# A change to a kernel

A Trainium2 kernel in Tile for eight cores. Each change is traced through the code before it is run; then its result is given, and at the end why.

## The inputs

From the reference program:

~~~python
kernel_name = 'mk_flamingo_gated_d2_seqx_r8_4fc3f5'
~~~

The reference program's inputs, by name, type and shape, before any split over the cores:

~~~text
x: bfloat16 [16, 128, 128]
ctx_1024: bfloat16 [16, 120, 128]
g_xattn: bfloat16 [2]
g_ffn: bfloat16 [2]
L0_xattn_Wq: bfloat16 [128, 128]
L0_xattn_bq: bfloat16 [128]
L0_xattn_Wk: bfloat16 [128, 128]
L0_xattn_bk: bfloat16 [128]
L0_xattn_Wv: bfloat16 [128, 128]
L0_xattn_bv: bfloat16 [128]
L0_xattn_Wo: bfloat16 [128, 128]
L0_xattn_bo: bfloat16 [128]
L0_ffn_norm_scale: bfloat16 [128]
L0_ffn_wg: bfloat16 [128, 16]
L0_ffn_bg: bfloat16 [16]
L0_ffn_w1: bfloat16 [16, 128, 256]
L0_ffn_b1: bfloat16 [16, 256]
L0_ffn_w2: bfloat16 [16, 128, 128]
L0_ffn_b2: bfloat16 [16, 128]
L1_xattn_Wq: bfloat16 [128, 128]
L1_xattn_bq: bfloat16 [128]
L1_xattn_Wk: bfloat16 [128, 128]
L1_xattn_bk: bfloat16 [128]
L1_xattn_Wv: bfloat16 [128, 128]
L1_xattn_bv: bfloat16 [128]
L1_ffn_W_exp: bfloat16 [128, 512]
L1_ffn_b_exp: bfloat16 [512]
L1_ffn_up_weights: bfloat16 [9, 256, 2, 2]
L1_ffn_up_bias: bfloat16 [512]
L1_ffn_down_weights: bfloat16 [9, 256, 2, 2]
L1_ffn_W_con: bfloat16 [512, 128]
L1_ffn_b_con: bfloat16 [128]
L1_ffn_down_bias: bfloat16 [128]
~~~

## The kernel

This version passes the check below.

~~~python
import math
import numpy as np
import ml_dtypes
import concourse.bass as bass
from concourse import mybir
ACTF = mybir.ActivationFunctionType
ALU = mybir.AluOpType
AX = mybir.AxisListType
F32 = mybir.dt.float32
BF16 = mybir.dt.bfloat16
CORES = ("core_a", "core_b", "hbm")
S, M, D, E = 128, 120, 128, 16
EPS = 1e-5
BIG = 3.0e38
def input_shard_spec():
    return {"x": (CORES, None, None), "ctx_1024": (CORES, None, None)}
C_ID = 0
C_MASK = 128
C_EROW = 132
C_N = 136
def _consts():
    c = np.zeros((128, C_N), np.float32)
    p = np.arange(128)
    c[p, C_ID + p] = 1
    for i in range(4):
        c[:, C_MASK + i] = (p % 32) // 8 == i
        c[:, C_EROW + i] = p % 32 == i
    return c.astype(ml_dtypes.bfloat16)
def _sel():
    z = np.zeros((128, 18, 128), np.float32)
    p = np.arange(128)
    for k in range(7):
        lo = 2 ** k
        n, c = p // (2 * lo), p // lo % 2
        if k < 4:
            z[n[c == 0], 2 * k, p[c == 0]] = 1
            z[n[c == 1], 2 * k + 1, p[c == 1]] = 1
        else:
            z[c * 2 ** (6 - k) + n, 4 + k, p] = 1
        z[2 * (p % lo) + c, 11 + k, p] = 1
    return z.reshape(128, 18 * 128).astype(ml_dtypes.bfloat16)
def kernel(tc, ins, outs):
    nc = tc.nc
    out = outs[0]
    cst = nc.inline_tensor(_consts(), name="ctab")
    csel = nc.inline_tensor(_sel(), name="ctab2")
    kclamp = 1.702 * 7.0 / (1.0 + math.exp(-1.702 * 7.0))
    with (
        tc.manual_schedule(),
        tc.tile_pool(name="w", bufs=1) as w,
        tc.tile_pool(name="a", bufs=1) as a,
        tc.tile_pool(name="ps", bufs=1, space=bass.MemoryType.PSUM) as ps,
    ):
        def prep(shape=(128, 512), dt=F32, tag="prep"):
            return ps.tile(list(shape), dt, name=tag, bufs=2 if tag in ("big0", "big1") else 1)
        def small(b, shape=(128, 512), dt=F32):
            return ps.tile(list(shape), dt, name=f"small{b}", bufs=1)
        def big(b, shape=(128, 512)):
            return ps.tile(list(shape), F32, name=f"big{b}", bufs=2)
        def sb(b, shape, dt, name, bufs=1):
            return a.tile(list(shape), dt, name=f"{name}_{b}", bufs=bufs)
        def tile(name, shape, dt=BF16):
            return w.tile(list(shape), dt, name=name)
        def load(t, src, eng=nc.sync):
            eng.dma_start(out=t, in_=src)
        row = lambda n: ins[n].rearrange("(r d) -> r d", d=128)
        colv = lambda n: ins[n].rearrange("(r p) -> p r", p=128)
        x_in = tile("x_in", [128, 2, 128])
        ct = tile("ct", [128, C_N])
        wk, wq, wv, wo = [tile(n, [128, 128]) for n in ("wk", "wq", "wv", "wo")]
        ctx = tile("ctx", [128, 2, 128])
        cols = tile("cols", [128, 14])
        brow = tile("brow", [1, 3, 128])
        gat = tile("gat", [128, 4])
        wg = tile("wg", [128, 16])
        bg = tile("bg", [128, 16])
        w1 = tile("w1", [128, E, 256])
        w2 = tile("w2", [128, E, 128])
        b2 = tile("b2", [16, 128])
        zs = tile("zs", [128, 18, 128])
        ut = tile("ut", [64, 16 * 127])
        dt_ = tile("dt_", [128, 1016])
        uv = tile("uv", [128, 2, 2, 4])
        dv = tile("dv", [128, 2, 2, 4])
        wexp = tile("wexp", [128, 512])
        wcon = tile("wcon", [128, 4, 128])
        wq1, wk1, wv1 = [tile(n, [128, 128]) for n in ("wq1", "wk1", "wv1")]
        brow2 = tile("brow2", [2, 128])
        upw = ins["L1_ffn_up_weights"].rearrange("k q a b -> k (q a b)")
        dnw = ins["L1_ffn_down_weights"].rearrange("k q a b -> k (q a b)")
        uoff = [16 * (2 ** k - 1) for k in range(7)]
        doff = [sum(2 ** (9 - q) for q in range(k)) for k in range(7)]
        w1d = ins["L0_ffn_w1"].rearrange("e h d -> h e d")
        ones = tile("ones", [128, 128])
        nc.vector.memset(ones[:], 1.0)
        hot = tile("hot", [128, 512])
        nc.gpsimd.memset(hot[:], 1.0)
        def heat(n, cols=512, tag="spare"):
            heater = prep((128, 512), F32, tag)
            for _ in range(n):
                nc.tensor.matmul(heater[:, 0:cols], hot[:, 0:128], hot[:, 0:cols], start=True, stop=True)
        load(x_in[:], ins["x"].rearrange("b s d -> s b d"))
        load(ct[:], cst[:, :])
        load(wk[:], ins["L0_xattn_Wk"][:, :])
        load(ctx[:M], ins["ctx_1024"].rearrange("b s d -> s b d"))
        load(wq[:], ins["L0_xattn_Wq"][:, :])
        load(cols[:, 1:2], colv("L0_xattn_bk"))
        load(cols[:, 0:1], colv("L0_xattn_bq"))
        load(wv[:], ins["L0_xattn_Wv"][:, :])
        load(wo[:], ins["L0_xattn_Wo"][:, :])
        load(wk1[:], ins["L1_xattn_Wk"][:, :])
        load(wq1[:], ins["L1_xattn_Wq"][:, :])
        load(cols[:, 4:5], colv("L1_xattn_bk"))
        load(cols[:, 3:4], colv("L1_xattn_bq"))
        load(gat[:, 0:2], ins["g_xattn"].rearrange("(a e) -> a e", a=1).broadcast_to([128, 2]))
        load(gat[:, 2:4], ins["g_ffn"].rearrange("(a e) -> a e", a=1).broadcast_to([128, 2]))
        load(cols[:, 13:14], colv("L0_xattn_bv"))
        load(brow[:, 1], row("L0_xattn_bo"))
        load(wv1[:], ins["L1_xattn_Wv"][:, :])
        load(brow[:, 2], row("L1_xattn_bv"))
        for t in range(2):
            load(uv[:, t], upw[7 + t].rearrange("(n o f) -> o n f", n=2, f=4))
        for t in range(2):
            load(dv[:, t], dnw[7 + t].rearrange("(n o f) -> o n f", n=2, f=4))
        zsd = csel[:, :].rearrange("p (z q) -> p z q", q=128)
        def up_load(k, eng):
            f = 4 * 2 ** k
            nn = 2 ** (6 - k)
            for c in range(2 if k >= 4 else 1):
                load(ut[c * nn:c * nn + nn, uoff[k]:uoff[k] + 4 * f].rearrange("n (j f) -> n j f", j=4)[:, :, 0:f - c],
                     upw[k].rearrange("(j n f) -> n j f", j=4, f=f)[:, :, c:f], eng)
        load(cols[:, 2:3], colv("L0_ffn_norm_scale"))
        b1z = tile("b1z", [128, 256])
        nc.vector.memset(b1z[:], 0.0)
        for c in range(2):
            load(b1z[64 * c:64 * c + 16], ins["L0_ffn_b1"][:, :])
        load(wg[:], ins["L0_ffn_wg"][:, :])
        load(bg[:], ins["L0_ffn_bg"].rearrange("(a e) -> a e", a=1).broadcast_to([128, 16]))
        load(w1[:, 0:4], w1d[:, 0:4])
        load(w1[:, 4:10], w1d[:, 4:10])
        load(zs[0:64, 0:11], zsd[0:64, 0:11])
        for k in (0, 1, 4, 5):
            up_load(k, nc.sync)
        load(w1[:, 10:16], w1d[:, 10:16])
        load(b2[:], ins["L0_ffn_b2"][:, :])
        load(w2[:], ins["L0_ffn_w2"].rearrange("e h d -> h e d"))
        def down_load(k, eng):
            r = 2 ** k
            nn = 2 ** (8 - k)
            load(dt_[0:2 * r, doff[k]:doff[k] + 2 * nn].rearrange("r (n f) -> r n f", n=nn),
                 dnw[k].rearrange("(n r f) -> r n f", n=nn, f=2), eng)
        load(wexp[:], ins["L1_ffn_W_exp"][:, :])
        load(zs[:, 11:18], zsd[:, 11:18])
        for k in range(7):
            down_load(k, nc.sync)
        load(cols[:, 9:13], colv("L1_ffn_b_exp"))
        load(wcon[:], ins["L1_ffn_W_con"].rearrange("(j o) d -> o j d", j=4))
        load(cols[:, 5:9], colv("L1_ffn_up_bias"))
        load(brow2[0:1], row("L1_ffn_b_con"))
        load(brow2[1:2], row("L1_ffn_down_bias"))
        mhalf = tile("mhalf", [128, 2], F32)
        nc.vector.memset(mhalf[:], -0.5)
        epsv = tile("epsv", [128, 2], F32)
        nc.vector.memset(epsv[:, 0:1], EPS)
        nc.vector.memset(epsv[:, 1:2], EPS * EPS / (1.0 + EPS))
        onef = tile("onef", [128, 1], F32)
        nc.vector.memset(onef[:], 1.0)
        warm = tile("warm", [128, 4], F32)
        nc.scalar.activation(warm[:, 0:1], mhalf[:, 0:1], ACTF.Exp)
        negm = [tile(f"negm{b}", [128, 4, 32]) for b in range(2)]
        lpad = [tile(f"lpad{b}", [128, 20], F32) for b in range(2)]
        vaug = [tile(f"vaug{b}", [128, E, 9]) for b in range(2)]
        for b in range(2):
            nc.gpsimd.memset(negm[b][:], 0.0)
            nc.gpsimd.memset(vaug[b][:], 1.0)
            nc.gpsimd.memset(lpad[b][:], BIG)
        for k in (6, 3):
            up_load(k, nc.gpsimd)
        def transpose(outp, in_, k=128):
            nc.tensor.transpose(outp, in_, ct[:k, C_ID:C_ID + k])
        def ln_stats(b, xt, tag, n=1):
            st = sb(b, [128, 6], F32, "st" + tag)
            mv = sb(b, [128, 2], F32, "mv" + tag)
            v = sb(b, [128, n], F32, "v" + tag)
            nc.vector.bn_stats(st[:], xt)
            nc.vector.bn_aggr(mv[:], st[:])
            nc.vector.tensor_tensor(v[:], mv[:, 1:2].broadcast_to([128, n]), epsv[:, 0:n], ALU.add)
            return mv, v
        def rpow(b, v, tag, n=1):
            r = sb(b, [128, n], F32, "r" + tag)
            nc.gpsimd.tensor_tensor(r[:], v[:], mhalf[:, 0:n], ALU.pow)
            return r
        def center(b, xt, mv, r, tag):
            xn = sb(b, [128, 128], BF16, "xn" + tag)
            nc.vector.tensor_scalar(xn[:], xt, mv[:, 0:1], r, op0=ALU.subtract, op1=ALU.mult)
            return xn
        def tsmall(b, t):
            p = small(b, (128, 128), BF16)
            transpose(p[:], t[:])
            return p
        x1, base, x2, x3 = [None] * 2, [None] * 2, [None] * 2, [None] * 2
        wT = tile("wT", [128, 4, 128])
        vec = tile("vec", [128, 3], F32)
        ctxT = tile("ctxT", [128, 2, M])
        kbd = [tile(f"kbd{b}", [128, 4, M]) for b in range(2)]
        tg = tile("tg", [128, 4], F32)
        mask = ct[:, C_MASK:C_MASK + 4].unsqueeze(2).broadcast_to([128, 4, M])
        mv, v, r1, xn1, xnT, qT = [None] * 2, [None] * 2, [None] * 2, [None] * 2, [None] * 2, [None] * 2
        for b in range(2):
            mv[b], v[b] = ln_stats(b, x_in[:, b], "1")
            r1[b] = rpow(b, v[b], "1")
        heat(6, 512)
        pw = prep((128, 128), BF16)
        transpose(pw[:], wk[:])
        nc.vector.tensor_copy(wT[:, 0], pw[:])
        for b in range(2):
            xn1[b] = center(b, x_in[:, b], mv[b], r1[b][:], "1")
        pc = prep((128, 2, 128), BF16, "big1")
        for b in range(2):
            nc.tensor.transpose(pc[:, b, 0:M], ctx[:M, b], ct[:M, C_ID:C_ID + M])
        nc.scalar.copy(ctxT[:], pc[:, :, 0:M])
        p = tsmall(0, xn1[0])
        xnT[0] = sb(0, [128, 128], BF16, "xnT")
        nc.scalar.copy(xnT[0][:], p[:])
        pw = prep((128, 128), BF16)
        transpose(pw[:], wq[:])
        nc.scalar.copy(wT[:, 1], pw[:])
        pk = prep((128, 2, M), F32, "big1")
        nc.tensor.matmul(pk[:], wT[:, 0], ctxT[:], start=True, stop=True)
        p = tsmall(1, xn1[1])
        xnT[1] = sb(1, [128, 128], BF16, "xnT")
        nc.scalar.copy(xnT[1][:], p[:])
        nc.vector.tensor_copy(vec[:, 0:2], cols[:, 0:2])
        nc.vector.scalar_tensor_tensor(kbd[0][:], pk[:, 0].unsqueeze(1).broadcast_to([128, 4, M]), vec[:, 1:2], mask,
                                       op0=ALU.add, op1=ALU.mult)
        kT1 = tile("kT1", [128, M])
        nc.scalar.activation(kT1[:], pk[:, 1], ACTF.Identity, bias=vec[:, 1:2])
        up_load(2, nc.gpsimd)
        nc.gpsimd.tensor_tensor(kbd[1][:], kT1[:].unsqueeze(1).broadcast_to([128, 4, M]), mask, ALU.mult)
        def query_mm(b):
            pq = small(b, (128, 128))
            nc.tensor.matmul(pq[:], wT[:, 1], xnT[b][:], start=True, stop=True)
            return pq
        def query(b, pq):
            qT[b] = sb(b, [128, 128], BF16, "qT")
            nc.vector.tensor_scalar(qT[b][:], pq[:], vec[:, 0:1], 8.0 ** -0.5, op0=ALU.add, op1=ALU.mult)
        def max_mm(b, j, tag):
            rr = slice(32 * j, 32 * j + 32)
            s1 = prep((128, 4, M), F32, tag)
            nc.tensor.matmul(s1[:].rearrange("p i k -> p (i k)"), qT[b][rr], kbd[b][rr].rearrange("p i k -> p (i k)"),
                             start=True, stop=True)
            return s1
        def max_red(b, j, s1):
            nc.vector.tensor_reduce(negm[b][:, j, 0:4], s1[:], axis=AX.X, op=ALU.max, negate=True)
        nT, pT = [None] * 2, [None] * 2
        def max_t(b, eng):
            pn = tsmall(b, negm[b][:].rearrange("p j c -> p (j c)").unsqueeze(1)[:, 0])
            nT[b] = sb(b, [128, 128], BF16, "nT")
            (nc.scalar.copy if eng else nc.vector.tensor_copy)(nT[b][:], pn[:])
            pT[b] = sb(b, [128, 4, 4, 128], BF16, "pT")
        def prob_mm(b, js, tags):
            s2 = [prep((128, 512), F32, t) for t in tags]
            for i in range(4):
                for j, s in zip(js, s2):
                    rr = slice(32 * j, 32 * j + 32)
                    o = s[:M, i * 128:i * 128 + 128]
                    nc.tensor.matmul(o, kbd[b][rr, i], qT[b][rr], start=True, stop=False)
                    nc.tensor.matmul(o, ct[rr, C_EROW + i:C_EROW + i + 1].broadcast_to([32, M]), nT[b][rr],
                                     start=False, stop=True)
            return s2
        def prob_exp(b, j, s):
            nc.scalar.activation(pT[b][:M, j].rearrange("p i q -> p (i q)"), s[:M], ACTF.Exp)
        po = [None] * 2
        def pv_mm(b, hs):
            if hs[0] == 0:
                po[b] = small(b, (128, E, 9))
            for h in hs:
                nc.tensor.matmul(po[b][:, h], pT[b][:M, h // 4, h % 4], vaug[b][:M, h], start=True, stop=True)
        obs = [None] * 2
        def attn_o(b):
            rec = sb(b, [128, E], F32, "rec")
            nc.vector.reciprocal(rec[:], po[b][:, :, 8])
            ob = obs[b] = sb(b, [128, E, 8], BF16, "ob")
            nc.vector.tensor_tensor(ob[:], po[b][:, :, 0:8], rec[:].unsqueeze(2).broadcast_to([128, E, 8]), ALU.mult)
        def attn_w(b, fill):
            pot = attn_w1(b)
            fill()
            return attn_w2(b, pot)
        def attn_w1(b):
            pot = small(b, (128, 128), BF16)
            transpose(pot[:], obs[b][:].rearrange("p h d -> p (h d)"))
            return pot
        def attn_w2(b, pot):
            oT = sb(b, [128, 128], BF16, "oT")
            nc.vector.tensor_copy(oT[:], pot[:])
            px = small(b, (128, 128))
            nc.tensor.matmul(px[:], oT[:], wT[:, 3], start=True, stop=True)
            return px
        def attn_x(b, px):
            x1[b] = tile(f"x1_{b}", [128, 128], F32)
            nc.vector.scalar_tensor_tensor(x1[b][:], px[:], tg[:, 0:1], xr[:, b], op0=ALU.mult, op1=ALU.add)
        ident4 = ct[:, C_ID:C_ID + 128].unsqueeze(1).broadcast_to([128, 4, 128])
        cu = tile("cu", [128, 2, 2, 2, 2])
        cd = tile("cd", [128, 2, 2, 2, 2])
        dgu = tile("dgu", [128, 4, 4, 128])
        dgd = tile("dgd", [128, 4, 4, 128])
        def diag_u(j, eng):
            eng.tensor_tensor(dgu[:, j], ident4,
                              cu[:, j // 2, j % 2].rearrange("p a b -> p (a b)").unsqueeze(2).broadcast_to([128, 4, 128]),
                              ALU.mult)
        def diag_d(i, eng):
            eng.tensor_tensor(dgd[:, i], ident4,
                              cd[:, i // 2, i % 2].rearrange("p a b -> p (a b)").unsqueeze(2).broadcast_to([128, 4, 128]),
                              ALU.mult)
        def coef_up():
            for j1 in range(2):
                for j0 in range(2):
                    nc.gpsimd.tensor_tensor(
                        cu[:, j1, j0],
                        uv[:, 1].rearrange("p i0 (i1 c) -> p c i1 i0", c=2)[:, j1],
                        uv[:, 0].rearrange("p n (i0 c) -> p n c i0", c=2)[:, j1, j0].unsqueeze(1).broadcast_to([128, 2, 2]),
                        ALU.mult)
        fu = [None, None]
        fuo = [8 * (2 ** k - 1) for k in range(7)]
        fus = tile("fus", [128, 1016])
        def sel_up(ks):
            if ks[0] == 0:
                fu[0], fu[1] = bank((128, 504)), bank()
            for k in ks:
                nn, lo = 2 ** (6 - k), 2 ** k
                dst = fu[1][:, 0:512] if k == 6 else fu[0][:, fuo[k]:fuo[k] + 8 * lo]
                if k >= 4:
                    src = ut[0:2 * nn, uoff[k]:uoff[k] + 16 * lo].rearrange("n (j r w c) -> n c j w r", j=4, w=2, c=2)
                    nc.tensor.matmul(dst.rearrange("p (j w r) -> p j w r", j=4, w=2), zs[0:2 * nn, 4 + k], src[:, 0],
                                     start=True, stop=True)
                    continue
                src = ut[0:nn, uoff[k]:uoff[k] + 16 * lo].rearrange("n (j r w c) -> n c j w r", j=4, w=2, c=2)
                for c in range(2):
                    nc.tensor.matmul(dst.rearrange("p (j w r) -> p j w r", j=4, w=2), zs[0:nn, 2 * k + c], src[:, c],
                                     start=(c == 0), stop=(c == 1))
        xn2T = [tile(f"xn2T{b}", [128, 128]) for b in range(2)]
        gT = [tile(f"gT{b}", [16, 128]) for b in range(2)]
        gbc = [tile(f"gbc{b}", [128, E, 128]) for b in range(2)]
        mv2, r2 = [None] * 2, [None] * 2
        b2s = tile("b2s", [16, 128])
        def moe_const():
            nc.vector.tensor_scalar(vec[:, 2:3], cols[:, 2:3], (1.0 + EPS) ** -0.5, None, op0=ALU.mult)
            nc.vector.tensor_scalar(tgs[:], tg[:, 2:3], gscale, None, op0=ALU.mult)
            nc.scalar.activation(b2s[:], b2[:], ACTF.Copy, scale=1.0 / gscale)
            b1o = b1z[64:80, 1:256:2]
            nc.vector.tensor_scalar(b1o, b1o, 1.0, None, op0=ALU.add)
        v2s = [None] * 2
        def ln2_ops(b):
            st = sb(b, [128, 6], F32, "st2")
            mv2[b] = sb(b, [128, 2], F32, "mv2")
            v2 = v2s[b] = sb(b, [128, 2], F32, "v2")
            r2[b] = sb(b, [128, 2], F32, "r2")
            nc.vector.bn_stats(st[:], x1[b][:])
            yield
            nc.vector.bn_aggr(mv2[b][:], st[:])
            yield
            nc.vector.tensor_tensor(v2[:], mv2[b][:, 1:2].broadcast_to([128, 2]), epsv[:], ALU.add)
            nc.gpsimd.tensor_tensor(r2[b][:, 1:2], v2[:, 1:2], mhalf[:, 0:1], ALU.pow)
        def ln2_a(b):
            for _ in ln2_ops(b):
                pass
            return v2s[b]
        def ln2_p(b, v2):
            nc.gpsimd.tensor_tensor(r2[b][:, 0:1], v2[:, 0:1], mhalf[:, 0:1], ALU.pow)
        def ln2_b(b):
            xn = center(b, x1[b][:], mv2[b], r2[b][:, 1:2], "2")
            return tsmall(b, xn)
        def ln2_c(b, p, eng):
            if eng:
                nc.scalar.activation(xn2T[b][:], p[:], ACTF.Copy, scale=vec[:, 2:3])
            else:
                nc.vector.tensor_scalar(xn2T[b][:], p[:], vec[:, 2:3], None, op0=ALU.mult)
        nmx, sel, th = [None] * 2, [None] * 2, [None] * 2
        def router_l(b):
            pl = small(b, (128, 16))
            nc.tensor.matmul(pl[:], xn2T[b][:], wg[:], start=True, stop=True)
            return pl
        mx = [None] * 2
        def router_a(b, pl):
            lp = lpad[b]
            nc.vector.tensor_tensor(lp[:, 0:16], pl[:], bg[:], ALU.add)
            yield
            mx[b] = sb(b, [128, 8], F32, "mx")
            nc.vector.max(mx[b][:], lp[:])
            yield
            nmx[b] = sb(b, [128, 1], F32, "nmx")
            nc.vector.tensor_scalar(nmx[b][:], mx[b][:, 4:5], -0.5, None, op0=ALU.mult)
        def router_s(b):
            lp = lpad[b]
            rep = sb(b, [128, 20], F32, "rep")
            nc.vector.match_replace(rep[:], mx[b][:], lp[:], -BIG)
            sel[b] = sb(b, [128, 16], F32, "sel")
            nc.vector.tensor_tensor(sel[b][:], rep[:, 0:16], lp[:, 0:16], ALU.not_equal)
        def router_t(b):
            th[b] = sb(b, [128, 16], F32, "th")
            nc.scalar.activation(th[b][:], lpad[b][:, 0:16], ACTF.Tanh, bias=nmx[b][:], scale=0.5)
        def router_c(b, pg):
            nc.vector.tensor_copy(gT[b][:], pg[:])
            gscr = nc.dram_tensor(f"gscr{b}", [16, 128], BF16)
            nc.sync.dma_start(out=gscr[:, :], in_=gT[b][:])
            nc.sync.dma_start(out=gbc[b][:], in_=gscr[:, :].rearrange("(a e) t -> a e t", a=1).broadcast_to([128, 16, 128]))
        def ffn_base(b):
            ln2_p(b, v2s[b])
            k = sb(b, [128, 3], F32, "bk")
            nc.gpsimd.tensor_tensor(k[:, 0:1], r2[b][:, 0:1], tg[:, 2:3], ALU.mult)
            nc.gpsimd.tensor_tensor(k[:, 1:2], k[:, 0:1], onef[:], ALU.add)
            nc.gpsimd.tensor_tensor(k[:, 2:3], k[:, 0:1], mv2[b][:, 0:1], ALU.mult)
            base[b] = tile(f"base{b}", [128, 128], F32)
            nc.gpsimd.tensor_scalar(base[b][:], x1[b][:], k[:, 1:2], k[:, 2:3], op0=ALU.mult, op1=ALU.subtract)
        py, vs = [None] * 2, [[None] * 4 for _ in range(2)]
        hs, sas, ubs = {}, {}, {}
        cycle = ["big1", "big1", "spare", "prep", "big0", "big0"]
        turn = [0]
        def bank(shape=(128, 512), dt=F32):
            turn[0] += 1
            return prep(shape, dt, cycle[(turn[0] - 1) % 6])
        def h_bias(b, q):
            hs[b, q] = [bank(), bank()]
            for c, h in enumerate(hs[b, q]):
                o = C_ID + 64 * c + 4 * q
                nc.tensor.matmul(h[:], b1z[64 * c:64 * c + 64, c:256:2],
                                 ct[64 * c:64 * c + 64, o:o + 4].unsqueeze(2).broadcast_to([64, 4, 128]),
                                 start=True, stop=False)
        def h_mm(b, q, c):
            for ei in range(4):
                nc.tensor.matmul(hs[b, q][c][:, ei * 128:ei * 128 + 128], w1[:, 4 * q + ei, c:256:2], xn2T[b][:],
                                 start=False, stop=(ei == 3))
        def h_all(b, q):
            h_bias(b, q)
            for c in range(2):
                h_mm(b, q, c)
        lscale = kclamp / 8.0
        gscale = 1.0 / (1.702 * lscale)
        tgs = tile("tgs", [128, 1], F32)
        def silu(b, q):
            sas[b, q] = sb(b, [128, 2, 512], BF16, "sa", 4)
            nc.scalar.activation(sas[b, q][:, 0], hs[b, q][0][:], ACTF.Silu, scale=1.702)
        def lin(b, q):
            nc.scalar.activation(sas[b, q][:, 1], hs[b, q][1][:], ACTF.Copy, scale=lscale)
        def glu_ops(b, q):
            cl = sb(b, [128, 2, 512], BF16, "cl", 2)
            nc.vector.tensor_scalar(cl[:], sas[b, q][:], -6.0 * lscale, kclamp, op0=ALU.max, op1=ALU.min)
            yield
            yield
            vs[b][q] = sb(b, [128, 512], BF16, "v", 4)
            nc.vector.tensor_tensor(vs[b][q][:], cl[:, 0], cl[:, 1], ALU.mult)
        def glu(b, q):
            for _ in glu_ops(b, q):
                pass
        def moe_y0(b):
            py[b] = small(b, (128, 128))
            nc.tensor.matmul(py[b][:], gT[b][:], b2s[:], start=True, stop=False)
        ss = {}
        def moe_s(b, q, eng=nc.vector):
            ss[b, q] = sb(b, [128, 512], BF16, "s", 4)
            eng.tensor_tensor(ss[b, q][:], vs[b][q][:], gbc[b][:, 4 * q:4 * q + 4].rearrange("p e t -> p (e t)"), ALU.mult)
        def moe_y(b, q, last=False):
            for ei in range(4):
                nc.tensor.matmul(py[b][:], ss[b, q][:, ei * 128:ei * 128 + 128], w2[:, 4 * q + ei],
                                 start=False, stop=(last and ei == 3))
        def moe_x(b):
            x2[b] = tile(f"x2_{b}", [128, 128])
            nc.vector.scalar_tensor_tensor(x2[b][:], py[b][:], tgs[:], base[b][:], op0=ALU.mult, op1=ALU.add)
        gcur = [None]
        def path_up(ks):
            for k in ks:
                lo = 2 ** k
                t = tile(f"g{k}", [128, 4, 2, lo])
                g = fus[:, 0:8].rearrange("p (j l) -> p j l", j=4) if k == 1 else gcur[0]
                nc.gpsimd.tensor_tensor(
                    t[:], fus[:, fuo[k]:fuo[k] + 8 * lo].rearrange("p (j w l) -> p j w l", j=4, w=2),
                    g.unsqueeze(2).broadcast_to([128, 4, 2, lo]), ALU.mult)
                gcur[0] = t[:].rearrange("p j w l -> p j (w l)")
        gbs = [None] * 2
        def router_ops(b):
            dn = sb(b, [128, 16], F32, "dn")
            nc.vector.tensor_scalar(dn[:], th[b][:], -1.0, 1.0, op0=ALU.mult, op1=ALU.add)
            nu = sb(b, [128, 16], F32, "nu")
            nc.vector.scalar_tensor_tensor(nu[:], th[b][:], 1.0, sel[b][:], op0=ALU.add, op1=ALU.mult)
            rd = sb(b, [128, 16], F32, "rd")
            nc.vector.reciprocal(rd[:], dn[:])
            yield
            gs = sb(b, [128, 16], F32, "gs")
            sm = sb(b, [128, 1], F32, "sm")
            nc.vector.scalar_tensor_tensor(gs[:], nu[:], 1.0, rd[:], op0=ALU.mult, op1=ALU.mult, accum_out=sm[:])
            yield
            rs = sb(b, [128, 1], F32, "rs")
            nc.vector.reciprocal(rs[:], sm[:])
            yield
            gbs[b] = sb(b, [128, 16], BF16, "gb")
            nc.vector.tensor_scalar(gbs[b][:], gs[:], rs[:], None, op0=ALU.mult)
        def weave(*gens):
            gens = list(gens)
            while gens:
                for g in list(gens):
                    if next(g, gens) is gens:
                        gens.remove(g)
        def router_b2(b):
            pg = small(b, (16, 128), BF16)
            transpose(pg[:], gbs[b][:])
            return pg
        def h_group(b, q):
            h_all(b, q)
            silu(b, q)
            lin(b, q)
        k1 = tile("k1", [128, 2, M])
        cq = tile("cq", [128, 2, M], F32)
        wqc = tile("wqc", [128, 128])
        wqm = tile("wqm", [128, 1], F32)
        wqj = tile("wqj", [128, 128])
        v1 = tile("v1", [128, 2, 128])
        AT = tile("AT", [128, 128])
        kq = tile("kq", [128, 1], F32)
        kqb = tile("kqb", [128, 1])
        wv1T = tile("wv1T", [128, 128])
        def l1_center():
            nc.scalar.activation(wqj[:], wq1[:], ACTF.Copy, scale=-1.0 / 128, accum_out=wqm[:])
            nc.scalar.activation(wqc[:], wq1[:], ACTF.Identity, bias=wqm[:])
        def l1_kv_a():
            ps_ = small(0, (128, 132))
            pa, pb = ps_[:, 0:128], ps_[:, 128:132]
            nc.tensor.matmul(pa, wk1[:], wqc[:], start=True, stop=True)
            nc.tensor.matmul(pb[:, 0:1], wqc[:], cols[:, 4:5], start=True, stop=True)
            nc.tensor.matmul(pb[:, 1:2], wk1[:], cols[:, 3:4], start=True, stop=True)
            nc.scalar.copy(AT[:], pa)
            nc.scalar.copy(kq[:], pb[:, 0:1])
            nc.scalar.copy(kqb[:], pb[:, 1:2])
        def l1_kv_t():
            pvt = small(1, (128, 128), BF16)
            transpose(pvt[:], wv1[:])
            nc.scalar.copy(wv1T[:], pvt[:])
        def l1_k_mm():
            pk1 = prep((128, 2, 256), F32, "big0")
            nc.tensor.matmul(pk1[:, 0, 0:2 * M], AT[:], ctxT[:].rearrange("p b k -> p (b k)"), start=True, stop=True)
            nc.tensor.matmul(pk1[:, 1, 0:2 * M], kqb[:].broadcast_to([128, 128]),
                             ctxT[:].rearrange("p b k -> p (b k)"), start=True, stop=True)
            nc.scalar.activation(k1[:].rearrange("p b k -> p (b k)"), pk1[:, 0, 0:2 * M], ACTF.Identity, bias=kq[:])
            nc.scalar.copy(cq[:].rearrange("p b k -> p (b k)"), pk1[:, 1, 0:2 * M])
        def l1_v_mm():
            pv1 = prep((128, 2, 128), F32, "big0")
            for b in range(2):
                nc.tensor.matmul(pv1[:M, b], ones[0:1, 0:M], brow[:, 2], start=True, stop=False)
                nc.tensor.matmul(pv1[:M, b], ctxT[:, b], wv1T[:], start=False, stop=True)
            nc.scalar.copy(v1[:M], pv1[:M])
        fds = tile("fds", [128, 1016])
        fdo = [sum(2 ** (9 - q) for q in range(k)) for k in range(7)]
        def sel_down():
            fd = [bank((128, 512)), bank((128, 504))]
            for k in range(7):
                r, nn = 2 ** k, 2 ** (8 - k)
                dst = fd[0][:, 0:512] if k == 0 else fd[1][:, fdo[k] - 512:fdo[k] - 512 + 2 * nn]
                nc.tensor.matmul(dst, zs[0:2 * r, 11 + k], dt_[0:2 * r, doff[k]:doff[k] + 2 * nn], start=True, stop=True)
            return fd
        hcur = [fds[:, fdo[6]:fdo[6] + 8]]
        def path_down(ks):
            for k in ks:
                nn = 2 ** (8 - k)
                t = tile(f"h{k}", [128, nn, 2])
                nc.gpsimd.tensor_tensor(
                    t[:], fds[:, fdo[k]:fdo[k] + 2 * nn].rearrange("p (n c) -> p n c", c=2),
                    hcur[0].unsqueeze(2).broadcast_to([128, nn, 2]), ALU.mult)
                hcur[0] = t[:].rearrange("p n c -> p (n c)")
        def coef_down():
            d7 = dv[:, 0].rearrange("p n (w c) -> p w n c", w=2)
            d8 = dv[:, 1].rearrange("p n (w c) -> p w n c", w=2)
            for i1 in range(2):
                nc.gpsimd.tensor_tensor(cd[:, i1], d7, d8[:, i1].unsqueeze(3).broadcast_to([128, 2, 2, 2]), ALU.mult)
        wup = tile("wup", [128, 4, 128])
        wdn = tile("wdn", [128, 4, 128])
        ubias = tile("ubias", [128, 4])
        wexpT = tile("wexpT", [128, 4, 128])
        PT = tile("PT", [128, 4, 128])
        wc = tile("wc", [128, 4, 128])
        gb_ = tile("gb_", [128, 4], F32)
        pet = [None]
        def fold_up_t_mm():
            pe = pet[0] = bank((128, 4, 128), BF16)
            for j in range(4):
                transpose(pe[:, j], wexp[:, j * 128:j * 128 + 128])
        def fold_up_a():
            pp_ = bank((128, 4, 128))
            pgb = bank((128, 4))
            for j in range(4):
                nc.tensor.matmul(pp_[:, j], gcur[0][:, j], wexpT[:, j], start=True, stop=True)
                nc.tensor.matmul(pgb[:, j:j + 1], gcur[0][:, j], cols[:, 9 + j:10 + j], start=True, stop=True)
            return pp_, pgb
        def fold_up_b(js):
            if js[0] == 0:
                pwu[0] = bank()
            for j in js:
                nc.tensor.matmul(pwu[0][:], PT[:, j], dgu[:, j].rearrange("p i o -> p (i o)"),
                                 start=(j == 0), stop=(j == 3))
        def fold_up_c():
            tb = tile("tb", [128, 4, 4], F32)
            nc.gpsimd.tensor_tensor(tb[:], cu[:].rearrange("p a b c d -> p (c d) (a b)"),
                                    gb_[:].unsqueeze(1).broadcast_to([128, 4, 4]), ALU.mult)
            t1 = tile("tb1", [128, 4, 2], F32)
            nc.gpsimd.tensor_tensor(t1[:], tb[:, :, 0:2], tb[:, :, 2:4], ALU.add)
            t2 = tile("tb2", [128, 4], F32)
            nc.gpsimd.tensor_tensor(t2[:], t1[:, :, 0], t1[:, :, 1], ALU.add)
            nc.gpsimd.tensor_tensor(ubias[:], t2[:], cols[:, 5:9], ALU.add)
        pwc, pwu = [None], [None]
        def fold_down_a(js):
            if js[0] == 0:
                pwc[0] = bank((128, 4, 128))
            for j in js:
                for i in range(4):
                    nc.tensor.matmul(pwc[0][:, j], dgd[:, i, j], wcon[:, i], start=(i == 0), stop=(i == 3))
        def fold_down_b():
            pwd = bank((128, 4, 128))
            h = hcur[0].rearrange("p (j i) -> p j i", j=4)
            for j in range(4):
                nc.tensor.matmul(pwd[:, j], h[:, j], wc[:, j], start=True, stop=True)
            return pwd
        B2 = range(2)
        st3 = [None] * 2
        psc, pr, ssum = [None] * 2, [None] * 2, [None] * 2
        st4 = [None] * 2
        def l1_scores(b, xT):
            psc[b] = small(b, (128, M))
            nc.tensor.matmul(psc[b][:], xT[:], k1[:, b], start=True, stop=True)
        def l1_xT(b, p):
            xT = sb(b, [128, 128], BF16, "xT3")
            nc.vector.tensor_copy(xT[:], p[:])
            return xT
        def l1_stats(b):
            st = sb(b, [128, 6], F32, "st3")
            nc.vector.bn_stats(st[:], x2[b][:])
            yield
            mv = sb(b, [128, 2], F32, "mv3")
            nc.vector.bn_aggr(mv[:], st[:])
            yield
            v = sb(b, [128, 1], F32, "v3")
            nc.vector.tensor_tensor(v[:], mv[:, 1:2], epsv[:, 0:1], ALU.add)
            vs3[b] = v
        vs3 = [None] * 2
        def l1_r(b):
            st3[b] = rpow(b, vs3[b], "3")
        scr, nm1 = [None] * 2, [None] * 2
        def l1_sc(b):
            scr[b] = sb(b, [128, M], F32, "scr")
            nc.vector.scalar_tensor_tensor(scr[b][:], psc[b][:], st3[b][:], cq[:, b], op0=ALU.mult, op1=ALU.add)
            yield
            nm1[b] = sb(b, [128, 1], F32, "nm")
            nc.vector.tensor_reduce(nm1[b][:], scr[b][:], axis=AX.X, op=ALU.max, negate=True)
        def l1_exp(b):
            pr[b] = sb(b, [128, M], BF16, "pr")
            ssum[b] = sb(b, [128, 1], F32, "ssum")
            nc.scalar.activation(pr[b][:], scr[b][:], ACTF.Exp, bias=nm1[b][:], accum_out=ssum[b][:])
        def l1_out_t(b):
            pp = small(b, (128, 128), BF16)
            transpose(pp[:M], pr[b][:])
            return pp
        prT, rg1 = [None] * 2, [None] * 2
        def l1_prT(b, pp):
            prT[b] = sb(b, [128, 128], BF16, "prT")
            nc.vector.tensor_copy(prT[b][:M], pp[:M])
        def l1_rg(b):
            rs = sb(b, [128, 1], F32, "rs1")
            nc.vector.reciprocal(rs[:], ssum[b][:])
            yield
            rg1[b] = sb(b, [128, 1], F32, "rg")
            nc.vector.tensor_scalar(rg1[b][:], rs[:], tg[:, 1:2], None, op0=ALU.mult)
        def l1_out_mm(b):
            pos = small(b, (128, 128))
            nc.tensor.matmul(pos[:], prT[b][:M], v1[:M, b], start=True, stop=True)
            return pos
        mv4, v4 = [None] * 2, [None] * 2
        def l1_x(b, pos):
            x3[b] = tile(f"x3_{b}", [128, 128], F32)
            nc.vector.scalar_tensor_tensor(x3[b][:], pos[:], rg1[b][:], x2[b][:], op0=ALU.mult, op1=ALU.add)
            yield
            st = sb(b, [128, 6], F32, "st4")
            nc.vector.bn_stats(st[:], x3[b][:])
            yield
            mv4[b] = sb(b, [128, 2], F32, "mv4")
            nc.vector.bn_aggr(mv4[b][:], st[:])
            yield
            v4[b] = sb(b, [128, 1], F32, "v4")
            nc.vector.tensor_tensor(v4[b][:], mv4[b][:, 1:2], epsv[:, 0:1], ALU.add)
        def l1_r4(b):
            st4[b] = rpow(b, v4[b], "4")
        every = [tile(f"every{b}", [128, 8, 128]) for b in B2]
        mine = [tile(f"mine{b}", [128, 128]) for b in B2]
        ubT = tile("ubT", [128, 128])
        nc.gpsimd.memset(ubT[:], 0.0)
        ph, gl = [None] * 2, [None] * 2
        def ffn_bias():
            pu = bank((4, 128), BF16)
            transpose(pu[:], ubias[:])
            return pu
        def ffn_up0(b):
            ph[b] = bank()
            nc.tensor.matmul(ph[b][:], ubT[:], ct[:, C_ID:C_ID + 4].unsqueeze(2).broadcast_to([128, 4, 128]),
                             start=True, stop=False)
        def ffn_n(b):
            return center(b, x3[b][:], mv4[b], st4[b][:], "4")
        def ffn_xT(b, p):
            xT = sb(b, [128, 128], BF16, "xT4")
            nc.vector.tensor_copy(xT[:], p[:])
            return xT
        def ffn_up(b, xT):
            for i in range(4):
                nc.tensor.matmul(ph[b][:, i * 128:i * 128 + 128], wup[:, i], xT[:], start=False, stop=(i == 3))
        def ffn_gelu(b):
            gl[b] = sb(b, [128, 4, 128], BF16, "gl")
            nc.scalar.activation(gl[b][:].rearrange("p i t -> p (i t)"), ph[b][:], ACTF.Gelu)
        def ffn_down_mm(b):
            pf = small(b, (128, 128))
            nc.tensor.matmul(pf[:], ones[0:2, 0:128], brow2[:], start=True, stop=False)
            for i in range(4):
                nc.tensor.matmul(pf[:], gl[b][:, i], wdn[:, i], start=False, stop=(i == 3))
            return pf
        def ffn_down_x(b, pf):
            nc.vector.scalar_tensor_tensor(mine[b][:], pf[:], tg[:, 3:4], x3[b][:], op0=ALU.mult, op1=ALU.add)
        pq0 = query_mm(0)
        pq1 = query_mm(1)
        query(0, pq0)
        query(1, pq1)
        heat(2)
        s = {}
        for j, t in enumerate(("big0", "big0", "big1", "big1")):
            s[0, j] = max_mm(0, j, t)
        max_red(0, 0, s[0, 0])
        max_red(0, 1, s[0, 1])
        pw = prep((128, 2, 128), BF16)
        transpose(pw[:, 0], wv[:])
        transpose(pw[:, 1], wo[:])
        nc.scalar.copy(wT[:, 2:4], pw[:])
        heat(2, 512, "small1")
        s[1, 0] = max_mm(1, 0, "big0")
        pv = prep((128, 2, 128), F32)
        for b in range(2):
            nc.tensor.matmul(pv[:M, b], ctxT[:, b], wT[:, 2], start=True, stop=True)
        for b in range(2):
            nc.scalar.copy(vaug[b][:M, :, 0:8], pv[:M, b].rearrange("p (h d) -> p h d", d=8))
        max_red(0, 2, s[0, 2])
        s[1, 1] = max_mm(1, 1, "big0")
        nc.scalar.activation(tg[:], gat[:], ACTF.Tanh)
        pb = prep((128, 128), F32, "spare")
        nc.tensor.matmul(pb[:], cols[:, 13:14].broadcast_to([128, 128]), wT[:, 3], start=True, stop=False)
        nc.tensor.matmul(pb[:], ones[0:1, 0:128], brow[:, 1], start=False, stop=True)
        max_red(0, 3, s[0, 3])
        tgo = tile("tgo", [128, 128], F32)
        xr = tile("xr", [128, 2, 128], F32)
        heat(1, 512, "small1")
        s[1, 2] = max_mm(1, 2, "big1")
        nc.scalar.activation(tgo[:], pb[:], ACTF.Copy, scale=tg[:, 0:1])
        for b in range(2):
            nc.gpsimd.tensor_tensor(xr[:, b], tgo[:], x_in[:, b], ALU.add)
        max_red(1, 0, s[1, 0])
        max_t(0, 1)
        l1_center()
        heat(1, 256, "small1")
        s[1, 3] = max_mm(1, 3, "big1")
        e0 = prob_mm(0, (0, 1), ("spare", "prep"))
        max_red(1, 1, s[1, 1])
        e0 += prob_mm(0, (2, 3), ("big0", "big0"))
        for j in range(2):
            prob_exp(0, j, e0[j])
        l1_kv_a()
        heat(1, 512, "small1")
        max_red(1, 2, s[1, 2])
        max_red(1, 3, s[1, 3])
        max_t(1, 0)
        heat(1, 512, "big1")
        e1 = prob_mm(1, (0, 1), ("big1", "big1"))
        for j in range(2, 4):
            prob_exp(0, j, e0[j])
        pv_mm(0, range(0, 8))
        pv_mm(0, range(8, 16))
        e1 += prob_mm(1, (2, 3), ("spare", "prep"))
        for j in range(4):
            prob_exp(1, j, e1[j])
        l1_kv_t()
        l1_k_mm()
        nc.scalar.activation(warm[:, 1:2], mhalf[:, 0:1], ACTF.Silu)
        coef_up()
        for j in range(4):
            diag_u(j, nc.gpsimd)
        coef_down()
        diag_d(0, nc.gpsimd)
        moe_const()
        attn_o(0)
        heat(1, 512, "big0")
        px0 = attn_w(0, lambda: heat(1, 512, "big0"))
        heat(1, 256, "big0")
        pv_mm(1, range(16))
        l1_v_mm()
        turn[0] = 0
        h_bias(0, 0)
        attn_x(0, px0)
        v20 = ln2_a(0)
        diag_d(1, nc.gpsimd)
        diag_d(2, nc.gpsimd)
        attn_o(1)
        pot1 = attn_w1(1)
        heat(2, 512, "big0")
        p = ln2_b(0)
        ln2_c(0, p, 0)
        pl0 = router_l(0)
        h_mm(0, 0, 0)
        px1 = attn_w2(1, pot1)
        attn_x(1, px1)
        silu(0, 0)
        h_mm(0, 0, 1)
        weave(ln2_ops(1), router_a(0, pl0))
        router_t(0)
        router_s(0)
        lin(0, 0)
        h_group(0, 1)
        sel_up(range(7))
        heat(1, 512, "small1")
        p = ln2_b(1)
        ln2_c(1, p, 1)
        nc.scalar.copy(fus[:, 0:504], fu[0][:])
        weave(router_ops(0), glu_ops(0, 0))
        h_bias(0, 2)
        for c in range(2):
            h_mm(0, 2, c)
        pl1 = router_l(1)
        silu(0, 2)
        lin(0, 2)
        pg0 = router_b2(0)
        weave(router_a(1, pl1))
        router_t(1)
        router_c(0, pg0)
        router_s(1)
        nc.scalar.copy(fus[:, 504:1016], fu[1][:])
        path_up(range(1, 7))
        diag_d(3, nc.gpsimd)
        h_group(0, 3)
        weave(router_ops(1), glu_ops(0, 1))
        h_group(1, 0)
        pg1 = router_b2(1)
        glu(0, 2)
        router_c(1, pg1)
        ffn_base(0)
        ffn_base(1)
        glu(0, 3)
        h_group(1, 1)
        glu(1, 0)
        h_group(1, 2)
        glu(1, 1)
        h_group(1, 3)
        moe_s(0, 1, nc.gpsimd)
        fold_up_t_mm()
        glu(1, 2)
        nc.scalar.copy(wexpT[:], pet[0][:])
        fd = sel_down()
        nc.scalar.copy(fds[:, 512:1016], fd[1][:])
        nc.scalar.copy(fds[:, 0:512], fd[0][:])
        glu(1, 3)
        moe_y0(0)
        for q in (2, 3, 0):
            moe_s(0, q)
            moe_y(0, q)
        moe_y(0, 1, True)
        moe_x(0)
        path_down((5, 4, 3))
        pp_, pgb = fold_up_a()
        nc.scalar.copy(gb_[:], pgb[:])
        nc.scalar.copy(PT[:], pp_[:])
        nc.scalar.activation(warm[:, 2:3], mhalf[:, 0:1], ACTF.Exp)
        p = tsmall(0, x2[0])
        moe_s(1, 0)
        g = l1_stats(0)
        next(g)
        xT0 = l1_xT(0, p)
        moe_s(1, 1)
        next(g)
        moe_s(1, 2)
        next(g, 0)
        moe_s(1, 3)
        l1_scores(0, xT0)
        moe_y0(1)
        for q in range(4):
            moe_y(1, q, q == 3)
        fold_down_a((0, 1))
        l1_r(0)
        path_down((2, 1))
        fold_up_c()
        moe_x(1)
        p = tsmall(1, x2[1])
        fold_down_a((2, 3))
        weave(l1_sc(0), l1_stats(1))
        xT1 = l1_xT(1, p)
        l1_exp(0)
        nc.scalar.copy(wc[:], pwc[0][:])
        l1_scores(1, xT1)
        l1_r(1)
        path_down((0,))
        fold_up_b((0, 1))
        pu = ffn_bias()
        nc.scalar.copy(ubT[0:4], pu[:])
        pp0 = l1_out_t(0)
        fold_up_b((2, 3))
        nc.scalar.copy(wup[:].rearrange("p j o -> p (j o)"), pwu[0][:])
        l1_prT(0, pp0)
        weave(l1_rg(0))
        pos0 = l1_out_mm(0)
        weave(l1_sc(1))
        l1_exp(1)
        weave(l1_x(0, pos0))
        l1_r4(0)
        pwd = fold_down_b()
        nc.scalar.copy(wdn[:], pwd[:])
        nc.scalar.activation(warm[:, 3:4], mhalf[:, 0:1], ACTF.Gelu)
        ffn_up0(0)
        ffn_up0(1)
        pp1 = l1_out_t(1)
        l1_prT(1, pp1)
        weave(l1_rg(1))
        pos1 = l1_out_mm(1)
        xn40 = ffn_n(0)
        g = l1_x(1, pos1)
        next(g)
        p = tsmall(0, xn40)
        next(g)
        xT0 = ffn_xT(0, p)
        weave(g)
        l1_r4(1)
        ffn_up(0, xT0)
        ffn_gelu(0)
        xn41 = ffn_n(1)
        p = tsmall(1, xn41)
        xT1 = ffn_xT(1, p)
        pf0 = ffn_down_mm(0)
        ffn_up(1, xT1)
        ffn_gelu(1)
        ffn_down_x(0, pf0)
        pf1 = ffn_down_mm(1)
        ffn_down_x(1, pf1)
        od = out.rearrange("(r t) (u v) d -> t r u (v d)", t=2, v=8)
        with tc.collective(replica_groups=[list(range(8))], shared_outs=[every[0][:], every[1][:]], sems=2) as cc:
            incs = []
            for b in B2:
                incs.append(cc.remote_dma_broadcast_einops(every[b][:], mine[b][:], remote_sem=cc.sems[b],
                                                           repeat="R (u v) f -> S (R u) v f", sizes={"v": 8}))
            for b in B2:
                cc.wait_inc(cc.sems[b], incs[b], acquire=[every[b][:]])
        for b in B2:
            nc.sync.dma_start(out=od[b], in_=every[b][:].rearrange("p v d -> p (v d)"))
~~~

## The check

Each version is built for the chip and then run in the instruction-level simulator with its race detector on. The run must end, and the outputs must be finite and agree with the reference within bounds. A version can fail by a data race, a semaphore race, a deadlock, NaN or inf, wrong values, a read of memory that it has not written, or a refusal by the build. The simulator fills memory that was never written with NaN and refuses most reads of bytes that still belong to an earlier tile. Tile gives a tile its slot at its first write; tiles of one tag take their slots in the order in which the code first writes them, while other ready work may be reordered; a deadlock over slots is found when the kernel is built.

## Change 1, to the kernel above

~~~diff
--- before.py
+++ after.py
@@ -819,6 +819,7 @@
         p = ln2_b(1)
         ln2_c(1, p, 1)
         nc.scalar.copy(fus[:, 0:504], fu[0][:])
+        ffn_base(0)
         weave(router_ops(0), glu_ops(0, 0))
         h_bias(0, 2)
         for c in range(2):
@@ -833,15 +834,14 @@
         router_s(1)
         nc.scalar.copy(fus[:, 504:1016], fu[1][:])
         path_up(range(1, 7))
-        diag_d(3, nc.gpsimd)
         h_group(0, 3)
         weave(router_ops(1), glu_ops(0, 1))
         h_group(1, 0)
         pg1 = router_b2(1)
         glu(0, 2)
         router_c(1, pg1)
-        ffn_base(0)
         ffn_base(1)
+        diag_d(3, nc.gpsimd)
         glu(0, 3)
         h_group(1, 1)
         glu(1, 0)
@@ -857,50 +857,54 @@
         nc.scalar.copy(fds[:, 0:512], fd[0][:])
         glu(1, 3)
         moe_y0(0)
+        pp_, pgb = fold_up_a()
+        nc.scalar.copy(gb_[:], pgb[:])
+        nc.scalar.copy(PT[:], pp_[:])
+        nc.scalar.activation(warm[:, 2:3], mhalf[:, 0:1], ACTF.Exp)
+        fold_down_a((0, 1))
         for q in (2, 3, 0):
             moe_s(0, q)
             moe_y(0, q)
         moe_y(0, 1, True)
         moe_x(0)
-        path_down((5, 4, 3))
-        pp_, pgb = fold_up_a()
-        nc.scalar.copy(gb_[:], pgb[:])
-        nc.scalar.copy(PT[:], pp_[:])
-        nc.scalar.activation(warm[:, 2:3], mhalf[:, 0:1], ACTF.Exp)
+        path_down((5, 4, 3, 2, 1))
+        fold_up_c()
+        fold_down_a((2, 3))
         p = tsmall(0, x2[0])
-        moe_s(1, 0)
+        fold_up_b((0, 1))
         g = l1_stats(0)
         next(g)
+        moe_s(1, 0)
+        next(g)
         xT0 = l1_xT(0, p)
+        next(g, 0)
         moe_s(1, 1)
-        next(g)
         moe_s(1, 2)
-        next(g, 0)
         moe_s(1, 3)
         l1_scores(0, xT0)
         moe_y0(1)
-        for q in range(4):
-            moe_y(1, q, q == 3)
-        fold_down_a((0, 1))
+        for q in range(3):
+            moe_y(1, q)
+        fold_up_b((2, 3))
+        moe_y(1, 3, True)
+        nc.scalar.copy(wc[:], pwc[0][:])
+        nc.scalar.copy(wup[:].rearrange("p j o -> p (j o)"), pwu[0][:])
         l1_r(0)
-        path_down((2, 1))
-        fold_up_c()
+        path_down((0,))
         moe_x(1)
+        pu = ffn_bias()
+        nc.scalar.copy(ubT[0:4], pu[:])
         p = tsmall(1, x2[1])
-        fold_down_a((2, 3))
+        ffn_up0(0)
+        ffn_up0(1)
         weave(l1_sc(0), l1_stats(1))
         xT1 = l1_xT(1, p)
         l1_exp(0)
-        nc.scalar.copy(wc[:], pwc[0][:])
         l1_scores(1, xT1)
         l1_r(1)
-        path_down((0,))
-        fold_up_b((0, 1))
-        pu = ffn_bias()
-        nc.scalar.copy(ubT[0:4], pu[:])
+        pwd = fold_down_b()
+        nc.scalar.copy(wdn[:], pwd[:])
         pp0 = l1_out_t(0)
-        fold_up_b((2, 3))
-        nc.scalar.copy(wup[:].rearrange("p j o -> p (j o)"), pwu[0][:])
         l1_prT(0, pp0)
         weave(l1_rg(0))
         pos0 = l1_out_mm(0)
@@ -908,30 +912,29 @@
         l1_exp(1)
         weave(l1_x(0, pos0))
         l1_r4(0)
-        pwd = fold_down_b()
-        nc.scalar.copy(wdn[:], pwd[:])
         nc.scalar.activation(warm[:, 3:4], mhalf[:, 0:1], ACTF.Gelu)
-        ffn_up0(0)
-        ffn_up0(1)
+        heat(2, 512, "spare")
         pp1 = l1_out_t(1)
         l1_prT(1, pp1)
         weave(l1_rg(1))
         pos1 = l1_out_mm(1)
-        xn40 = ffn_n(0)
         g = l1_x(1, pos1)
         next(g)
+        next(g)
+        xn40 = ffn_n(0)
         p = tsmall(0, xn40)
         next(g)
-        xT0 = ffn_xT(0, p)
         weave(g)
         l1_r4(1)
+        xT0 = ffn_xT(0, p)
+        heat(2, 512, "spare")
         ffn_up(0, xT0)
         ffn_gelu(0)
         xn41 = ffn_n(1)
         p = tsmall(1, xn41)
         xT1 = ffn_xT(1, p)
+        ffn_up(1, xT1)
         pf0 = ffn_down_mm(0)
-        ffn_up(1, xT1)
         ffn_gelu(1)
         ffn_down_x(0, pf0)
         pf1 = ffn_down_mm(1)
~~~

### Trace

1. Hunks in order.
- `ffn_base(0)` moves up, ahead of `weave(router_ops(0), ...)`: GpSimd work on `r2`, `tg`, `mv2`, `x1[0]`, `base0`.
- `diag_d(3)` moves behind `ffn_base(1)`: `dgd[:, 3]`.
- `fold_up_a`, its copies and `fold_down_a((0, 1))` move ahead of the MoE sums; `path_down`, `fold_up_c`, `fold_down_a((2, 3))`, `fold_up_b`, `ffn_bias` and both `ffn_up0` move earlier. These touch the tags that `bank()` hands out.
- `fold_down_b` now follows `ffn_up0`.
- `heat(2, 512, "spare")` is added twice: before `pp1 = l1_out_t(1)` and before `ffn_up(0, xT0)`.
- The steps of `l1_stats(0)` and `l1_x(1)` and some tail calls are permuted.

2. Is `ffn_base(0)` early for its inputs? `ln2_p(b, v2s[b])` needs v2 of item 0, from `v20 = ln2_a(0)`; `mv2[0]`, `x1[0]` and `tg` are also written earlier. Its result is read only in `moe_x(0)`. This placement holds.

3. `diag_d(3)` still precedes `fold_down_a`, whose matmuls read `dgd[:, i, j]` for i = 0..3. `cd` comes from `coef_down()`, far earlier. GpSimd reaches `diag_d(3)` after `ffn_base(1)`, which needs only item 1's norm data, so no TensorE work later in the queue is needed.

4. Bank turns, counted from `turn[0] = 0` with the six-entry cycle big1, big1, spare, prep, big0, big0:
- h(0,0) 1-2 big1; h(0,1) 3 spare, 4 prep; `sel_up` 5-6 big0; h(0,2) 7-8 big1; h(0,3) 9 spare, 10 prep.
- h(1,0) 11-12 big0; h(1,1) 13-14 big1; h(1,2) 15 spare, 16 prep; h(1,3) 17-18 big0.
- `fold_up_t_mm` 19 big1; `sel_down` 20 big1, 21 spare; `fold_up_a` 22 prep, 23 big0; `fold_down_a` 24 big0; `fold_up_b` 25 big1; `ffn_bias` 26 big1.
- New from here: `ffn_up0(0)` 27 spare, `ffn_up0(1)` 28 prep, `fold_down_b` 29 big0.
Before the change 27 was `fold_down_b`, and `ph[0]`, `ph[1]` had prep and big0.

5. Do turns 22 to 29 find free slots? 22 follows h(1,2)'s lin, 23 and 24 follow h(1,3)'s reads, 25 follows the `wexpT` copy, 26 the `fds[:, 0:512]` copy, 27 the `fds[:, 512:1016]` copy, 28 the `PT` copy, 29 the `gb_` copy. All those readers are issued earlier and depend on nothing later. Good.

6. Next, the first `heat(2, 512, "spare")`. It calls `prep((128, 512), F32, "spare")`, and `bufs=2 if tag in ("big0", "big1") else 1` gives "spare" one slot. That slot's owner is turn 27, `ph[0]`, opened by `ffn_up0(0)` with `stop=False`. Who still uses `ph[0]`? `ffn_up(0, xT0)` writes it, then `ffn_gelu(0)` reads it: `nc.scalar.activation(gl[b]..., ph[b][:], ACTF.Gelu)`. Both are written after this heat.

7. The wait ring: the heat's first matmul needs `ph[0]` released; release needs `ffn_gelu(0)`; that needs the matmuls of `ffn_up(0, xT0)`; those are on TensorE behind the heat. The kernel is under `tc.manual_schedule()`, so the written order on TensorE is expected to stand, and the Trainium skill states that MATMULs start and complete in program order. The heat can therefore never start. Could reordering rescue it? Nothing depends on the heater's result, so only hoisting later TensorE work over the blocked heat would; `xT0` also rests on `pp1` and the item-1 path written between, as far as queue order goes. The second heat, also ahead of `ffn_up(0, xT0)`, would hit the same slot again.

8. Does the heat perhaps reuse the slot without waiting? The tile is a fresh one of the same tag, and a slot goes over only after all accessors of the earlier tile; overwriting is not an alternative.

9. Remaining places. `psc`, `pp`, `pos` on small0/small1 alternate as written and each is read before its successor. `moe_y(1, 3, True)` closes item 1's group after `fold_up_b((2, 3))`, which uses another bank. `ubT[0:4]` is copied before `ffn_up0`, and the rest is zeroed by the memset. `wc` is copied after `fold_down_a((2, 3))`.

10. Generators: `l1_stats(0)` gets three advances, so `vs3[0]` exists before `l1_r(0)`. `l1_x(1)` gets three and then `weave(g)`, so `v4[1]` exists before `l1_r4(1)`. `ffn_up(1, xT1)` ahead of `ffn_down_mm(0)` is only a reorder.

11. Weighing: steps 6 and 7 give one clear fault, a one-slot "spare" tag taken by `ph[0]` and asked for by a heater ahead of the work that frees it. No other fault was found. The forecast is a deadlock over slots, found when the kernel is built; the only doubt is reordering past the blocked heat.

Verdict before the run: it deadlocks (chance of passing: 5 in 100).

### Result

The version deadlocked.

~~~text
concourse.bass_interp.DeadlockException: Deadlock detected!
Tile spare_1062 (needed by I-1063, InstMatmult from kernel.py::101) is waiting for a slot of tag 'spare' (without tag= or offset=, a tile's tag is its name) of pool 'ps' (bufs=1); all of that tag's slots are held by spare_1005.
If the tiles on a line above must be live at the same time, raise bufs= for their tag or give some of them another tag.
Core 0, ins I-1064, InstMatmult from kernel.py::101 deadlocked waiting for instruction I-1063, InstMatmult from kernel.py::101 to start in instruction I-1064
Core 0, ins I-1066, InstMatmult from kernel.py::180 deadlocked waiting for instruction I-1064, InstMatmult from kernel.py::101 to start in instruction I-1066
Core 0, ins I-1068, InstTensorCopy from kernel.py::662 deadlocked waiting for instruction I-1066, InstMatmult from kernel.py::180 to complete in instruction I-1068
Core 0, ins I-1070, InstReciprocal from kernel.py::665 deadlocked waiting for instruction I-1068, InstTensorCopy from kernel.py::662 to start in instruction I-1070
Core 0, ins I-1072, InstTensorScalarPtr from kernel.py::668 deadlocked waiting for instruction I-1070, InstReciprocal from kernel.py::665 to complete in instruction I-1072
Core 0, ins I-1074, InstMatmult from kernel.py::671 deadlocked waiting for instruction I-1068, InstTensorCopy from kernel.py::662 to complete in instruction I-1074
Core 0, ins I-1074, InstMatmult from kernel.py::671 deadlocked waiting for instruction I-1066, InstMatmult from kernel.py::180 to start in instruction I-1074
Core 0, ins I-1076, InstTensorScalarPtr from kernel.py::676 deadlocked waiting for instruction I-1072, InstTensorScalarPtr from kernel.py::668 to complete in instruction I-1076
Core 0, ins I-1076, InstTensorScalarPtr from kernel.py::676 deadlocked waiting for instruction I-1074, InstMatmult from kernel.py::671 to complete in instruction I-1076
Core 0, ins I-1076, InstTensorScalarPtr from kernel.py::676 deadlo
~~~

## Trying a fix

Steps 6 and 7 found it: `spare_1062` is the first heater, its matmuls I-1063 and I-1064 at line 101, and the holder `spare_1005` is turn 27, `ph[0]`. Both added heats need a tag whose tiles are finished: "big1", last used by turns 25 and 26.

~~~diff
--- before.py
+++ after.py
@@ -914,5 +914,5 @@
         l1_r4(0)
         nc.scalar.activation(warm[:, 3:4], mhalf[:, 0:1], ACTF.Gelu)
-        heat(2, 512, "spare")
+        heat(2, 512, "big1")
         pp1 = l1_out_t(1)
         l1_prT(1, pp1)
@@ -928,5 +928,5 @@
         l1_r4(1)
         xT0 = ffn_xT(0, p)
-        heat(2, 512, "spare")
+        heat(2, 512, "big1")
         ffn_up(0, xT0)
         ffn_gelu(0)
~~~

`pwu[0]` and `pu` hold the two "big1" slots; their last readers, the `wup` and `ubT[0:4]` copies, are written before either heat and need nothing behind it. `ph[0]` and `ph[1]` keep spare and prep until their Gelu. The tag exists already, so PSUM stays at eight banks. The small tags and the moved folds recount cleanly; what remains is a fault hidden behind the build's deadlock, which looks unlikely. Chance of passing: 92 in 100.

The patched version passed the check.

The run confirms that both heaters can take "big1" and that the build's deadlock hid no second fault that this check finds; the patched version was not run on a chip. The patch cures the fault. It gives up no part of the change: both heaters, the early `ffn_up0` and the moved folds stay. "big0" would also serve, as its last tiles are emptied by the `wc` and `wdn` copies; no run tested either hunk alone.

## Why change 1 failed

The rule comes from the code and the message: `prep` gives two slots only to "big0" and "big1", so a new "spare" tile waits for the last access to the one before it. In the first kernel turn 27 was `fold_down_b`, emptied by the `wdn` copy; `ph` sat on "prep" and "big0", and no heater on "spare" followed.

On a chip. The build stops while the instructions are being ordered, so no program exists and nothing reaches a chip.

The trace in hindsight. The forecast was right. Steps 4, 6 and 7 decided it, and they hold.

Step 3 is false in "which needs only item 1's norm data": `ffn_base(1)` also reads `tg`, `onef` and `x1[1]`. All are written earlier, so its closing stands. Step 1's "These touch the tags that `bank()` hands out" is too wide: `path_down` and `fold_up_c` run on GpSimd over SBUF tiles and take no bank. The count in step 4 leaves them out, so nothing rests on it.

The doubt in step 7, whether later work could be moved over the blocked heat, is settled by the message: the TensorE work behind the heater waits for it. The second heater was never reached; that it would meet the same slot follows from the code and was not run in isolation, and the patched version moves it too.

To carry over. When a change adds a tile under a fixed tag or reorders calls of a rotating bank picker, recount which tile then holds the slot that each new tile takes, and check that the last access to it needs nothing queued behind the new tile's first write.
